# A change to a kernel

A Trainium2 kernel in raw Bass. Each change is traced through the code before it is run; then its result is given, and at the end why.

## The inputs

From the reference program:

~~~python
kernel_name = 'mk_adj_preln_d4_adj_128_38d3dd'
~~~

The reference program's inputs, by name, type and shape:

~~~text
x: float32 [64, 256, 128]
adj: float32 [256, 256]
L0_gnn_b_lin: float32 [256]
L0_gnn_a: float32 [256]
L1_gnn_Wi: float32 [128, 128]
L1_gnn_bi: float32 [128]
L1_gnn_We: float32 [256, 1]
L1_gnn_be: float32 [1]
L1_gnn_Wn: float32 [256, 128]
L1_gnn_bn: float32 [128]
L1_gnn_Wm: float32 [256, 128]
L1_gnn_bm: float32 [128]
L2_gnn_q: float32 [128, 128]
L2_gnn_k: float32 [128, 128]
L2_gnn_v: float32 [128, 128]
L3_gnn_w3_w: float32 [128, 256]
L3_gnn_w3_b: float32 [128]
L3_gnn_u3_w: float32 [128, 128]
L3_gnn_u3_b: float32 [128]
L3_gnn_w4_w: float32 [128, 256]
L3_gnn_w4_b: float32 [128]
L3_gnn_w5_w: float32 [128, 256]
L3_gnn_w5_b: float32 [128]
L3_gnn_u5_w: float32 [128, 128]
L3_gnn_u5_b: float32 [128]
~~~

## The kernel

This version passes the check below. Parts that the changes do not touch are left out, as marked.

~~~python
from contextlib import ExitStack
import concourse.bass as bass
from concourse import mybir
F32 = mybir.dt.float32
ALU = mybir.AluOpType
ACT = mybir.ActivationFunctionType
AXIS = mybir.AxisListType
P = 128
N = 256
NB = N // P
E = 256
EC = E // P
NEG_SLOPE0 = 0.2
MASK_ALPHA1 = 0.005
LN_EPS = 1e-5
STEPS = 5
LOGIT_BOUND2 = 8.0
GROUPS = 4
ROWS = P // GROUPS
LOTS_B = EC * ROWS
LOTS = 2 * LOTS_B
RING = 12
BLOCKS = GROUPS * NB
SIDES = 2
SIDE_BLOCKS = BLOCKS // SIDES
SIGNED = 3
SUMMED_EVERY, SUMMED_AT = 4, 1
SUMMED_ROWS = [row for row in range(ROWS) if row % SUMMED_EVERY == SUMMED_AT]
SUMMED_NODES = N // ROWS * len(SUMMED_ROWS)
FIRST_ROW = (30, 28)
SIGNED_FROM, SIGNED_TO = 5, 2
FIRST_SUMS = 1
LEAD = 3
POST = (dict(score=5, exp=6, transpose=11, copy=12, aggregate=15, tanh=17, residual=18),
        dict(score=5, exp=6, transpose=14, copy=16, aggregate=22, tanh=24, residual=25))
PRE = (dict(stats=36, factors=38, norm=40, transpose=45, copy=47, project=56, evacuate=59),
       dict(stats=31, factors=33, norm=35, transpose=39, copy=42, project=47, evacuate=50))
LN1 = dict(stats=20, factors=22, norm=23, transpose=28, copy=29)
L1 = dict(shift=24, project=32, exp=34, elu=35, edge_terms=40, edge_copy=42, source=43, tanh=44, mask=46, halves=47, aggregate=49, agg_copy=52, receive=56, recv_exp=58, recv_elu=59, out=61, residual=63)
LN2 = dict(stats=64, factors=66, norm=68, transpose=70, copy=72)
L2 = dict(project=78, copy=81, scores=86, tanh=89, exp=90, mask=93, aggregate=103, residual=106)
LN3 = dict(stats=107, factors=109, norm=111, transpose=115, copy=118)
L3_FROM, L3_PERIOD, L3_FIRST_MESSAGE, L3_FIRST_CANDIDATE = 118, 25, 115, 2
L3 = dict(message=0, copy=3, gates=5, reset=9, update=11, candidate=13, z_gate=15, tanh=16, state=19, transpose=21, out=22, back=23)
def layer3_lot(s, stage):
    return (L3_FROM + s * L3_PERIOD + L3[stage]) % LOTS
LOADS0, LOADS_REST = 3, 22
SETUP_REST = dict(vector_raw=12, transpose=14, vector_turned=20, product=24, vector_product=30, ready=34)
DVE_CONST_A_WIDE, DVE_CONST_ALL = 5, 9
DVE_REST_TURNED, DVE_REST_ALL = 6, 7
VECTOR_BLOCK, VECTOR_START, SCALAR_BLOCK, POOL_BLOCK, POOL_START, VECTOR_SUMMED, POOL_SIGNED = 2.67, 0.69, 3.57, 4.75, 0.1, 3.92, 5.43
AHEAD = 3
LARGEST = 3.4028234e38
VECTOR, POOL, SCALAR = range(3)
def group_half(n):
    return divmod(n, NB)
class Plan:
    def __init__(self, turn):
        self.turn, self.has_sums = turn, turn >= FIRST_SUMS
        self.entries = [self.side_entries(side) for side in range(SIDES)]
        self.lots_half = len(self.entries[0])
        self.without = [LOTS_B * (n + 1) // (LOTS_B - self.lots_half) - 1 for n in range(LOTS_B - self.lots_half)]
        self.lot_number = [sum(self.has_lot(n) for n in range(t)) for t in range(LOTS + 1)]
        self.lots_turn = self.lot_number[LOTS]
        self.sum_lots = [t for t in range(LOTS) if self.sum_blocks(t)]
        self.shares = self.share_blocks()
        self.spare = self.spare_blocks()
        self.pieces = [self.vector_pieces(t) for t in range(LOTS)]
    def side_entries(self, side):
        rows = [(FIRST_ROW[side] + n) % ROWS for n in range(ROWS)]
        summed = SUMMED_ROWS if self.has_sums else []
        return [(row, c, row in summed) for row in rows for c in range(EC) if not (row in summed and c)]
    def has_lot(self, t):
        return t % LOTS_B not in self.without
    def entry(self, t, n):
        return self.entries[n // SIDE_BLOCKS][self.lot_number[t] % self.lots_half]
    def last_lot(self, y):
        return max(t for t in range(y * LOTS_B, (y + 1) * LOTS_B) if self.has_lot(t))
    def sum_blocks(self, t):
        return [n for n in range(BLOCKS) if self.has_lot(t) and self.entry(t, n)[2]]
    def signed_blocks(self, t):
        made = []
        for order, k in enumerate(self.sum_lots):
            for place, n in enumerate(self.sum_blocks(k)):
                at = max(k - SIGNED_FROM + place * (SIGNED_FROM - SIGNED_TO) // (SIDE_BLOCKS - 1), k - k % LOTS_B)
                if at == t:
                    made.append((order, k, n, place))
        return made
    def stage_costs(self):
        vector, scalar, pool = [0.0] * LOTS, [0.0] * LOTS, [0.0] * LOTS
        def put(costs, table, at, **stages):
            for name, cost in stages.items():
                book(costs, at + table[name], cost)
        def book(costs, t, cost):
            costs[t % LOTS] += cost / 2
            costs[(t - AHEAD) % LOTS] += cost / 2
        for h in range(2):
            half = h * LOTS_B
            if self.turn or h:
                put(vector, POST[h], half, score=7, transpose=1.5, residual=3.4)
                put(scalar, POST[h], half, exp=8, copy=3, tanh=5)
            put(vector, PRE[h], half, stats=7.0)
            put(scalar, PRE[h], half, norm=7.7, copy=2.7, evacuate=32)
            put(pool, PRE[h], half, factors=12)
            if self.has_sums:
                book(pool, half, 11)
        if self.turn:
            for ln in (LN1, LN2, LN3):
                put(vector, ln, 0, stats=12.5)
                put(scalar, ln, 0, norm=15.4, copy=4.8)
                put(pool, ln, 0, factors=12)
            put(pool, L1, 0, shift=13, halves=13)
            put(vector, L1, 0, elu=10, source=8, mask=12, agg_copy=6, recv_elu=10, residual=6)
            put(scalar, L1, 0, exp=5.7, edge_copy=4.8, tanh=14.2, agg_copy=4.8, recv_exp=5.7)
            put(vector, L2, 0, mask=11.4, residual=11.8)
            put(scalar, L2, 0, copy=9.6, tanh=9.6, exp=9.5)
        for s in range(STEPS):
            for costs, stages in ((vector, dict(update=7, state=18, out=6 if s == STEPS - 1 else 0)),
                                  (scalar, dict(copy=4.8, reset=5.7, z_gate=5.7, tanh=5.7, back=4.8 if s < STEPS - 1 else 0))):
                for stage, cost in stages.items():
                    lot = layer3_lot(s, stage)
                    if self.turn >= (1 if lot >= L3_FIRST_MESSAGE else 2):
                        book(costs, lot, cost)
        return vector, scalar, pool
    def share_blocks(self):
        vector, scalar, pool = self.stage_costs()
        shares, v, s, q = [], 0.0, 0.0, 0.0
        for t in range(LOTS):
            sums = self.sum_blocks(t)
            plain = [n for n in range(BLOCKS) if n not in sums]
            def costs(share):
                d, g, a = share
                return (v + (VECTOR_START * (1 + d % 2) + d * VECTOR_BLOCK if d else 0.0), q + (POOL_START + g * POOL_BLOCK if g else 0.0), s + a * SCALAR_BLOCK)
            q += POOL_SIGNED * len(self.signed_blocks(t))
            if self.has_lot(t):
                v += len(sums) * VECTOR_SUMMED
                d, g, a = share = min(((d, len(plain) - d - a, a) for d in range(0 if sums else NB, len(plain), NB) for a in range(1, len(plain) + 1 - d)),
                                      key=lambda share: sorted(costs(share), reverse=True))
# ... lines 139 to 146 left out
    def spare_blocks(self):
        spare = [0] * LOTS
        for h in range(2):
            for at in (POST[h]["transpose"], PRE[h]["stats"], PRE[h]["stats"]):
                spare[h * LOTS_B + at] += 1
        for ln in (LN1, LN2, LN3):
            spare[ln["stats"]] += 2
        for at in (L1["elu"], L1["recv_elu"], L2["residual"]):
            spare[at] += 1
        for s in range(STEPS):
            spare[layer3_lot(s, "state")] += 2
        return spare
    def vector_pieces(self, t):
        sums = self.sum_blocks(t)
        plain = [n for n in self.shares[t][VECTOR] if n not in sums]
        pieces = []
        for side in range(SIDES):
            of_side = [n for n in plain if n // SIDE_BLOCKS == side]
            even = len(of_side) - len(of_side) % 2
            if even:
                pieces.append((of_side[0], of_side[0] + even))
            pieces += [(n, n + 1) for n in of_side[even:]]
        pieces += [(n, n + 1) for n in sums]
        held = []
        for _ in range(self.spare[t]):
            if len(pieces) > 1:
                held.insert(0, pieces.pop())
            elif pieces and pieces[0][1] - pieces[0][0] > 1:
                first, end = pieces.pop()
                middle = end - 2 if end - first > 2 else end - 1
                pieces.append((first, middle))
                held.insert(0, (middle, end))
        return pieces + held, len(pieces)
    def node(self, t, n):
        g, half = group_half(n)
        return half * P + g * ROWS + self.entry(t, n)[0]
    def signed_node(self, t, n):
        g, half = group_half(n)
        return (half * GROUPS + g) * len(SUMMED_ROWS) + SUMMED_ROWS.index(self.entry(t, n)[0])
PLANS = [Plan(turn) for turn in range(3)]
def plan_of(m):
    return PLANS[min(m, 2)]
def gnn_stack(nc, x, adj, L0_b, L0_a, L1_Wi, L1_bi, L1_We, L1_be, L1_Wn, L1_bn, L1_Wm, L1_bm, L2_q, L2_k, L2_v,
              L3_w3_w, L3_w3_b, L3_u3_w, L3_u3_b, L3_w4_w, L3_w4_b, L3_w5_w, L3_w5_b, L3_u5_w, L3_u5_b, out):
    BATCHES = x.shape[0]
    PAIRS = BATCHES // 2
    PLACE, ROUND, MADE = {}, {}, {}
    counts, number = {}, 0
    for m in range(PAIRS):
        plan = plan_of(m)
        for t in range(LOTS):
            if plan.has_lot(t):
# ... lines 199 to 206 left out
    class Turn:
        def __init__(self, m):
            self.m = m
            self.has_main = m < PAIRS
            self.has_post = [1 <= m <= PAIRS, self.has_main]
            self.has_l12 = 1 <= m <= PAIRS
            self.has_l3 = m >= 2
            self.pre_next = m < PAIRS - 1
            self.plan = plan_of(m)
        def at(self, per_turn, more):
            return per_turn * self.m + more
    def need(eng, sem, value):
        if value > 0:
            eng.wait_ge(sem, value)
    def run_turns(eng, body):
        for m in range(PAIRS + 2):
            body(Turn(m))
    with ExitStack() as ctx:
        def sb(name, shape):
            return ctx.enter_context(nc.sbuf_tensor(name, shape, F32))
        def bank(name):
            return ctx.enter_context(nc.psum_tensor(name, [P, 512], F32))
        def sem(name):
            return ctx.enter_context(nc.semaphore(name))
# ... lines 231 to 233 left out
        A = sb("A", [P, NB, N])
        AT = sb("AT", [P, NB, N])
# ... lines 236 to 252 left out
        be = sb("be", [P, 1])
        We_src = sb("We_src", [P, P])
# ... lines 255 to 262 left out
        G = sb("G", [P, P])
        W345 = sb("W345", [P, 3, P])
        qT, kT, u3T, u5T_half = (turned[:, n, :] for n in range(4))
        X0 = sb("X0", [P, 2, NB, P])
        H0 = sb("H0", [P, 2, NB, P])
        H0T = sb("H0T", [P, 2, N])
        U = sb("U", [P, 2, EC, N])
# ... lines 270 to 273 left out
        U_ceiling = sb("U_ceiling", [P, 2, SUMMED_NODES])
        signed = sb("signed", [P, SIGNED, SIDE_BLOCKS, N])
        W = sb("W", [P, 2, EC, N])
        ring = sb("ring", [P, RING, GROUPS, NB * N])
        st0 = sb("st0", [P, NB, 6])
        mv0 = sb("mv0", [P, NB, 2])
        var0 = sb("var0", [P, NB])
        rstd0 = sb("rstd0", [P, NB])
        minus_mean0 = sb("minus_mean0", [P, NB])
        shift0 = sb("shift0", [P, NB])
        neg_score = sb("neg_score", [P, NB, N])
        prob = neg_score
        probT = sb("probT", [P, NB, N])
        neg_max = sb("neg_max", [P, NB])
        row_sum = sb("row_sum", [P, NB])
        inv_sum = sb("inv_sum", [P, NB])
        half_inv = sb("half_inv", [P, NB])
        tanh0 = sb("tanh0", [P, NB, P])
        a_wide = tanh0
        X1 = sb("X1", [P, 4, P])
        X1_shifted = sb("X1_shifted", [P, 4, P])
        X2 = sb("X2", [P, 4, P])
        X3 = sb("X3", [P, 4, P])
        X3_held = sb("X3_held", [P, 4, P])
        OUT = sb("OUT", [P, 4, P])
        st = sb("st", [P, 3, 4, 6])
        mv = sb("mv", [P, 3, 4, 2])
        var = sb("var", [P, 3, 4])
        rstd = sb("rstd", [P, 3, 4])
        minus_mean = sb("minus_mean", [P, 3, 4])
        shift = sb("shift", [P, 3, 4])
        h1 = sb("h1", [P, 4, P])
        h1T = sb("h1T", [P, 2 * N])
        exp1 = sb("exp1", [P, 2 * N])
        xhT = sb("xhT", [P, 2 * N])
        xh = sb("xh", [P, 4, P])
        src_bias = sb("src_bias", [P, 4])
        edge = sb("edge", [P, 2, NB, N])
        edge_sum = sb("edge_sum", [P, 2 * N])
        aggT = sb("aggT", [P, 2 * N])
        selfT = sb("selfT", [P, 2 * N])
        HV = sb("HV", [P, 4, P + 1])
        weight2 = sb("weight2", [P, 2, NB, N])
        inv2 = sb("inv2", [P, 4])
        h2, h2T, exp1r, YT, recvT, logit2 = h1, h1T, exp1, exp1, aggT, edge
        raw3 = logit2[:].rearrange("p y r n -> p (y r n)")[:, 0:6 * P].rearrange("p (n k) -> p n k", n=3)
        raw2, rawu = (weight2[:, 0, n].rearrange("p (n k) -> p n k", n=2) for n in range(NB))
        maskT_tmp = weight2[:, 1]
        h3T = sb("h3T", [P, 2 * N])
        h3 = sb("h3", [P, 4, P])
        mT = sb("mT", [P, 2 * N])
        tr = sb("tr", [P, 2 * N])
        rh = sb("rh", [P, 2 * N])
        diff = sb("diff", [P, 2 * N])
        S = [bank("S0"), bank("S1")]
        W_bank = [bank("W0"), bank("W1")]
        W_scalar = side = [bank("V0"), bank("V1")]
        R0, R1 = bank("R0"), bank("R1")
        loaded = sem("loaded")
# ... lines 333 to 337 left out
        freed = [sem(f"freed{n}") for n in range(RING)]
# ... lines 339 to 354 left out
        edge_psum, src_ready, xh_ready, edge_tanh, edge_ready = (sem(n) for n in "edge_psum src_ready xh_ready edge_tanh edge_ready".split())
# ... lines 356 to 360 left out
        exp2_ready, weight2_ready, agg2_psum, inv2_ready, x3_ready = (sem(n) for n in "exp2_ready weight2_ready agg2_psum inv2_ready x3_ready".split())
# ... lines 362 to 366 left out
        def layer3_at(turn, t):
            pair = turn.m - 1 if t >= L3_FIRST_MESSAGE else turn.m - 2
            if t == L3_FIRST_MESSAGE:
                step, p = 0, L3["message"]
            else:
                step, p = divmod((t - L3_FROM) % LOTS, L3_PERIOD)
                if t in (L3_FIRST_CANDIDATE, L3_FIRST_CANDIDATE + 1):
                    p = {L3_FIRST_CANDIDATE: L3["candidate"], L3_FIRST_CANDIDATE + 1: L3["candidate"] - 1}[t]
                if step == 0 and p == L3["message"]:
                    step = STEPS
            return pair, step, (p if 0 <= pair < PAIRS and step < STEPS else None)
        def layer3_parts(pair, s):
            if pair < PAIRS - 1 or s == 0:
                return [(slice(0, 2 * N), slice(0, 2 * NB), R0, R1, STEPS * pair + s + 1, (STEPS - 1) * pair + s)]
            return [(slice(y * N, (y + 1) * N), slice(y * NB, (y + 1) * NB), (R0, S[0])[y], (R1, S[1])[y],
                     STEPS * pair + 2 * s + y, (STEPS - 1) * pair + (2 * s - 2 + y if s > 1 else 1)) for y in range(2)]
        def rows(ap):
            return ap.rearrange("p (r d) -> p r d", d=P)
        block = ctx.enter_context(nc.Block())
        @block.sync
        def _(sp):
            def load(dst, src, done=loaded_rest):
                sp.dma_start(dst, src, allow_slow_non_contiguous=True).then_inc(done, 16)
            sp.sem_inc(out_stored, 16)
            sp.dma_start(X0[:, 0], x_rows[0]).then_inc(x_loaded, 16)
            load(A[:], adj.rearrange("(r p) j -> p r j", p=P), loaded)
            load(a_col[:], L0_a.rearrange("(c p) -> p c", p=P), loaded)
# ... lines 394 to 410 left out
            def body(turn):
                for y in range(2):
                    if turn.has_main and (y == 0 or turn.pre_next):
# ... lines 414 to 416 left out
                        b = turn.at(2, y + 1)
                        sp.dma_start(X0[:, 1 - y], x_rows[b]).then_inc(x_loaded, 16)
                if turn.has_l3:
                    sp.wait_ge(out_ready, turn.at(1, -1))
# ... lines 421 to 431 left out
        def _(gp):
            gp.memset(ident[:], 0.0).then_inc(gp_const, 1)
            gp.wait_ge(gp_const, 1)
            gp.affine_select(out=ident[:], in_=ident[:], compare_op=ALU.not_equal, fill=1.0, base=0,
                             pattern=[[-1, P]], channel_multiplier=1).then_inc(gp_const, 1)
            gp.wait_ge(dve_const, 1)
            def factors(var_, minus_mean_, rstd_, shift_, width, sem_in, sem_rstd, sem_shift, value):
                gp.wait_ge(sem_in, value)
                gp.tensor_tensor(rstd_, var_, minus_half[:, 0:width], ALU.pow).then_inc(sem_rstd, 1)
                gp.wait_ge(sem_rstd, value)
                gp.tensor_tensor(shift_, minus_mean_, rstd_, ALU.mult).then_inc(sem_shift, 1)
            def pre(value):
                factors(var0[:], minus_mean0[:], rstd0[:], shift0[:], NB, pre_eps, pre_rstd, pre_shift, value)
            def norm(n, turn):
                factors(var[:, n], minus_mean[:, n], rstd[:, n], shift[:, n], 4, ln_eps[n], ln_rstd[n], ln_shift[n], turn.at(1, 0))
            def blocks(turn, t):
                y, p = divmod(t, LOTS_B)
                if p == 0:
                    gp.wait_ge(u_ready, turn.at(2, y + 1))
                    gp.wait_ge(w_ready, turn.at(2, y + 1))
                    if turn.plan.has_sums:
                        gp.tensor_scalar(U_floor[:, y], U_signed[:, y], sigma_limit[:], None, ALU.min)
                        gp.tensor_scalar(U_ceiling[:, y], U_signed[:, y], sigma_limit[:], None, ALU.max).then_inc(clamps_ready, 1)
                for order, k, n, at in turn.plan.signed_blocks(t):
                    number = len(turn.plan.sum_lots) * (turn.m - FIRST_SUMS) + order
                    if at == 0 and k == min(n for n in turn.plan.sum_lots if n >= y * LOTS_B):
                        gp.wait_ge(clamps_ready, turn.at(2, y + 1 - 2 * FIRST_SUMS))
                    if at == 0 and number >= SIGNED:
                        taken = divmod(number - SIGNED, len(turn.plan.sum_lots))
                        taken = taken[0] + FIRST_SUMS, turn.plan.sum_lots[taken[1]]
                        gp.wait_ge(by_dve[PLACE[taken]], MADE[(*taken, VECTOR)])
                    i = turn.plan.signed_node(k, n)
                    made = gp.tensor_scalar(signed[:, number % SIGNED, at], W_signed[:, y], U_ceiling[:, y, i:i + 1], U_floor[:, y, i:i + 1], ALU.min, ALU.max)
                    if at == SIDE_BLOCKS - 1:
                        made.then_inc(signed_ready, 1)
                if not turn.plan.shares[t][POOL]:
                    return
                place = PLACE[turn.m, t]
                need(gp, freed[place], ROUND[turn.m, t])
                for n in turn.plan.shares[t][POOL]:
                    g, half = group_half(n)
                    i, c = turn.plan.node(t, n), turn.plan.entry(t, n)[1]
                    last = gp.tensor_scalar(ring[:, place, g, half * N:(half + 1) * N], W[:, y, c], LARGEST,
                                            U[:, y, c, i:i + 1], ALU.min, ALU.max)
                last.then_inc(by_pool[place], 1)
            def layer1(t, turn):
                pair = turn.at(1, 0)
                if t == L1["shift"]:
                    if turn.m == 1:
                        gp.wait_ge(loaded_rest, 16 * LOADS_REST)
                        gp.wait_ge(dve_rest_const, DVE_REST_ALL)
                    need(gp, x2_ready, turn.at(1, -1))
                    gp.wait_ge(x1_ready, turn.at(2, 0))
                    gp.tensor_tensor(X1_shifted[:], X1[:], bm_half[:].unsqueeze(1).to_broadcast([P, 4, P]), ALU.add).then_inc(x1_shifted, 1)
                if t == L1["halves"]:
                    gp.wait_ge(edge_ready, pair)
                    gp.tensor_tensor(edge_sum[:].rearrange("p (y n) -> p y n", y=2), edge[:, :, 0], edge[:, :, 1], ALU.add).then_inc(edge_halves, 1)
            pre(1)
            def body(turn):
                for t in range(LOTS):
                    y, p = divmod(t, LOTS_B)
                    if turn.has_main:
                        blocks(turn, t)
                    if turn.has_l12:
                        layer1(t, turn)
                    if p == PRE[y]["factors"] and turn.has_main and (y == 0 or turn.pre_next):
                        pre(turn.at(2, y + 2))
                    for n, ln in enumerate((LN1, LN2, LN3)):
                        if t == ln["factors"] and turn.has_l12:
                            norm(n, turn)
            run_turns(gp, body)
        @block.vector
        def _(dve):
            def constant(ins, step, done=dve_const):
                ins.then_inc(done, 1)
                dve.wait_ge(done, step)
# ... lines 508 to 529 left out
            def setup_rest(t):
                if t == SETUP_REST["vector_raw"]:
# ... lines 532 to 538 left out
                    constant(dve.tensor_tensor(bias3[:, 2:3], cols[:, 4:5], cols[:, 6:7], ALU.add), 1, dve_rest_const)
                    constant(dve.tensor_scalar(bias3[:, 0:2], bias3[:, 0:2], 0.5, None, ALU.mult), 2, dve_rest_const)
                    constant(dve.tensor_scalar(maskT_tmp, AT[:], 0.0, -0.5 * MASK_ALPHA1, ALU.not_equal, ALU.mult), 3, dve_rest_const)
                    constant(dve.tensor_scalar(maskT_tmp, maskT_tmp, 0.5 * MASK_ALPHA1, None, ALU.add), 4, dve_rest_const)
                    dve.scalar_tensor_tensor(maskT[:], AT[:], 0.5, maskT_tmp, ALU.mult, ALU.add)
                if t == SETUP_REST["vector_turned"]:
                    dve.wait_ge(pe_rest_const, 1)
                    dve.tensor_copy(turned[:, 0:3], R1[:, 0:3 * P].rearrange("p (n k) -> p n k", n=3))
                    dve.tensor_scalar(turned[:, 3], R1[:, 3 * P:4 * P], 0.5, None, ALU.mult)
                    constant(dve.tensor_copy(W345[:], R0[:, 0:3 * P].rearrange("p (n k) -> p n k", n=3)), 5, dve_rest_const)
                    constant(dve.tensor_tensor(W345[:, 0], W345[:, 0], W345[:, 1], ALU.subtract), DVE_REST_TURNED, dve_rest_const)
                if t == SETUP_REST["vector_product"]:
                    dve.wait_ge(pe_rest_const, 2)
                    constant(dve.tensor_copy(G[:], R0[:, 0:P]), DVE_REST_ALL, dve_rest_const)
            lot = dict(pieces=[], done=0)
            def start_lot(turn, t):
                pieces, at_once = turn.plan.pieces[t]
                lot.update(turn=turn, t=t, pieces=pieces, done=0)
                need(dve, freed[PLACE[turn.m, t]], ROUND[turn.m, t])
                if t % LOTS_B == 0:
                    dve.wait_ge(w_ready, turn.at(2, t // LOTS_B + 1))
                while lot["done"] < at_once:
                    one_piece()
            def one_piece():
                if lot["done"] == len(lot["pieces"]):
                    return
                t = lot["t"]
                y, p = divmod(t, LOTS_B)
                turn = lot["turn"]
                place = PLACE[turn.m, t]
                first, end = lot["pieces"][lot["done"]]
                row, c, is_sum = turn.plan.entry(t, first)
                g, half = group_half(first)
                w = W_bank[y][:, c * N:(c + 1) * N]
                if is_sum:
                    number, at = len(turn.plan.sum_lots) * (turn.m - FIRST_SUMS) + turn.plan.sum_lots.index(t), first % SIDE_BLOCKS
                    if at == 0:
                        dve.wait_ge(signed_ready, number + 1)
# ... lines 577 to 592 left out
            def finish_lot():
                while lot["done"] < len(lot["pieces"]):
                    one_piece()
# ... lines 596 to 610 left out
            def post(p, y, value, lots_done):
                if p == POST[1 - y]["score"]:
                    dve.wait_ge(*lots_done)
                    need(dve, probT_psum, value - 1)
                    for r in range(NB):
                        last = dve.tensor_tensor_reduce(neg_score[:, r], S[y][:, r * N:(r + 1) * N], A[:, r], -1.0, LARGEST,
                                                        ALU.add, ALU.min, accum_out=neg_max[:, r:r + 1])
                    last.then_inc(max_ready, 1)
                if p == POST[1 - y]["transpose"]:
                    dve.wait_ge(prob_ready, value)
                    dve.reciprocal(inv_sum[:], row_sum[:]).then_inc(inv_ready, 1)
                    one_piece()
                    dve.wait_ge(inv_ready, value)
                    dve.tensor_scalar(half_inv[:], inv_sum[:], 0.5, None, ALU.mult).then_inc(half_inv_ready, 1)
                if p == POST[1 - y]["residual"]:
                    dve.wait_ge(tanh0_ready, value)
                    dve.scalar_tensor_tensor(X1[:, NB * y:NB * y + NB], tanh0[:], 0.5, X0[:, y], ALU.mult,
                                             ALU.add).then_inc(x1_ready, 1)
            def stats(t, ln, n, src, pair):
                if t == ln["stats"]:
                    for r in range(4):
                        last = dve.bn_stats(st[:, n, r], src[:, r])
                    last.then_inc(ln_stats[n], 1)
                    one_piece()
                    dve.wait_ge(ln_stats[n], pair)
                    for r in range(4):
                        last = dve.bn_aggr(mv[:, n, r], st[:, n, r])
                    last.then_inc(ln_mv[n], 1)
                    one_piece()
                    dve.wait_ge(ln_mv[n], pair)
                    dve.tensor_scalar(minus_mean[:, n], mv[:, n, :, 0], -1.0, None, ALU.mult)
                    dve.tensor_scalar(var[:, n], mv[:, n, :, 1], LN_EPS, None, ALU.add).then_inc(ln_eps[n], 1)
            def elu(bank_, bias, exp_, dst, sem_exp, sem_min, sem_out, turn):
                dve.wait_ge(sem_exp, turn.at(1, 0))
                dve.tensor_scalar(exp_[:], exp_[:], 1.0, 1.0, ALU.min, ALU.subtract).then_inc(sem_min, 1)
                one_piece()
                dve.wait_ge(sem_min, turn.at(1, 0))
                dve.scalar_tensor_tensor(dst[:], bank_[:], bias, exp_[:], ALU.add, ALU.max).then_inc(sem_out, 1)
            def layer1(t, turn):
                pair = turn.at(1, 0)
                if t == LN1["stats"]:
                    dve.wait_ge(x1_ready, turn.at(2, 0))
                stats(t, LN1, 0, X1, pair)
                if t == L1["elu"]:
                    elu(W_bank[1], cols[:, 0:1], exp1, xhT, xh_exp, xh_min, xhT_ready, turn)
                if t == L1["source"]:
                    dve.wait_ge(xh_ready, pair)
                    for n in range(4):
                        last = dve.tensor_tensor_reduce(exp1[:, n * P:(n + 1) * P], xh[:, n], We_src[:], 0.5, be[:],
                                                        ALU.mult, ALU.add, accum_out=src_bias[:, n:n + 1])
                    last.then_inc(src_ready, 1)
                if t == L1["mask"]:
                    dve.wait_ge(edge_tanh, pair)
                    for y in range(2):
                        last = dve.scalar_tensor_tensor(edge[:, y], edge[:, y], 1.0, maskT[:], ALU.add, ALU.mult)
                    last.then_inc(edge_ready, 1)
                if t == L1["agg_copy"]:
                    dve.wait_ge(agg1_psum, pair)
                    dve.tensor_tensor(selfT[:], xhT[:], S[1][:], ALU.mult).then_inc(selfT_ready, 1)
                if t == L1["recv_elu"]:
                    elu(S[1], cols[:, 1:2], exp1r, recvT, recv_exp, recv_min, recvT_ready, turn)
                if t == L1["residual"]:
                    dve.wait_ge(out1_psum, pair)
                    dve.wait_ge(x1_shifted, pair)
                    dve.tensor_tensor(X2[:], S[1][:].rearrange("p (r d) -> p r d", r=4), X1_shifted[:],
                                      ALU.add).then_inc(x2_ready, 1)
            def layer2(t, turn):
                pair = turn.at(1, 0)
                if t == LN2["stats"]:
                    dve.wait_ge(x2_ready, pair)
                stats(t, LN2, 1, X2, pair)
                if t == L2["mask"]:
                    dve.wait_ge(exp2_ready, pair)
                    dve.tensor_tensor(weight2[:], weight2[:], AT[:].unsqueeze(1).to_broadcast([P, 2, NB, N]),
                                      ALU.mult).then_inc(weight2_ready, 1)
                if t == L2["residual"]:
                    dve.wait_ge(agg2_psum, pair)
                    for y, bank_ in enumerate((S[0], W_bank[0])):
                        sums = bank_[:, 0:NB * (P + 1)].rearrange("p (r d) -> p r d", r=NB)
                        last = dve.reciprocal(inv2[:, NB * y:NB * y + NB], sums[:, :, P])
                    last.then_inc(inv2_ready, 1)
                    one_piece()
                    dve.wait_ge(inv2_ready, pair)
                    need(dve, x3_held, turn.at(16, -16))
                    for n in range(4):
                        bank_, r = (S[0], W_bank[0])[n // NB], n % NB
                        last = dve.scalar_tensor_tensor(X3[:, n], bank_[:, r * (P + 1):r * (P + 1) + P], inv2[:, n:n + 1],
                                                        X2[:, n], ALU.mult, ALU.add)
                    last.then_inc(x3_ready, 1)
            def layer3(t, turn):
                if turn.has_l12:
                    if t == LN3["stats"]:
                        dve.wait_ge(x3_ready, turn.at(1, 0))
                    stats(t, LN3, 2, X3, turn.at(1, 0))
                pair, s, p = layer3_at(turn, t)
                if p is None:
                    return
                for cols_, blocks_, messages, gates, step, _ in layer3_parts(pair, s):
                    if p == L3["update"]:
                        dve.wait_ge(tr_ready, step)
                        dve.scalar_tensor_tensor(rh[:, cols_], tr[:, cols_], 1.0, h3T[:, cols_], ALU.add, ALU.mult).then_inc(rh_ready, 1)
                    if p == L3["state"]:
                        dve.wait_ge(cand_ready, step)
                        dve.tensor_tensor(diff[:, cols_], messages[:, cols_], h3T[:, cols_], ALU.subtract).then_inc(diff_ready, 1)
                        one_piece()
                        dve.wait_ge(diff_ready, step)
                        dve.wait_ge(tz_ready, step)
                        dve.scalar_tensor_tensor(messages[:, cols_], gates[:, cols_], 1.0, diff[:, cols_], ALU.add,
                                                 ALU.mult).then_inc(gated_ready, 1)
                        one_piece()
                        dve.wait_ge(gated_ready, step)
                        dve.scalar_tensor_tensor(h3T[:, cols_], messages[:, cols_], 0.5, h3T[:, cols_], ALU.mult,
                                                 ALU.add).then_inc(state_ready, 1)
                    if p == L3["out"] and s == STEPS - 1:
                        dve.wait_ge(state_psum, step)
                        dve.wait_ge(out_stored, turn.at(32, -48))
                        dve.wait_ge(x3_held, 16 * (pair + 1))
                        dve.tensor_tensor(OUT[:, blocks_], rows(gates[:, cols_]), X3_held[:, blocks_], ALU.add).then_inc(out_ready, 1)
# ... lines 729 to 731 left out
            def half_done(turn, y):
                last = turn.m - 1 + y, plan_of(turn.m - 1 + y).last_lot(1 - y)
                return freed[PLACE[last]], ROUND[last] + 1
# ... lines 735 to 752 left out
        def _(act):
# ... lines 754 to 767 left out
            def pre(p, y, value):
# ... lines 769 to 773 left out
                if p == PRE[1 - y]["copy"]:
                    act.wait_ge(h0T_psum, value)
                    act.activation(H0T[:, y], side[y][:, 0:N], ACT.Copy).then_inc(h0T_ready, 1)
                if p == PRE[1 - y]["evacuate"]:
                    act.wait_ge(uw_psum, value)
# ... lines 779 to 786 left out
                    act.activation(W_signed[:, y], W_bank[y][:, N:2 * N], ACT.Identity, scale=sigma[:])
                    act.activation(W[:, y], W_bank[y][:].rearrange("p (c n) -> p c n", c=EC), ACT.Copy).then_inc(u_evacuated, 1)
                    act.wait_ge(u_evacuated, value)
                    act.activation(W_scalar[y][:], W_bank[y][:], ACT.Copy).then_inc(w_ready, 1)
            def post(p, y, value):
                if p == POST[1 - y]["exp"]:
                    act.wait_ge(max_ready, value)
                    for r in range(NB):
                        last = act.activation(prob[:, r], neg_score[:, r], ACT.Exp, bias=neg_max[:, r:r + 1], scale=-1.0,
                                              accum_out=row_sum[:, r:r + 1])
                    last.then_inc(prob_ready, 1)
                if p == POST[1 - y]["copy"]:
                    act.wait_ge(probT_psum, value)
                    act.activation(probT[:], side[y][:].rearrange("p (r i) -> p r i", r=NB), ACT.Copy).then_inc(probT_ready, 1)
                if p == POST[1 - y]["tanh"]:
                    act.wait_ge(attn_psum, value)
                    act.wait_ge(half_inv_ready, value)
                    for r in range(NB):
                        last = act.activation(tanh0[:, r], side[y][:, r * P:(r + 1) * P], ACT.Tanh, scale=half_inv[:, r:r + 1])
                    last.then_inc(tanh0_ready, 1)
            def norm(t, ln, n, src, dst, pair):
                if t == ln["norm"]:
                    act.wait_ge(ln_shift[n], pair)
                    for r in range(4):
                        last = act.activation(dst[:, r], src[:, r], ACT.Relu, bias=shift[:, n, r:r + 1], scale=rstd[:, n, r:r + 1])
                    last.then_inc(h_ready[n], 1)
            def layer1(t, turn):
                pair = turn.at(1, 0)
                norm(t, LN1, 0, X1, h1, pair)
                if t == LN1["copy"]:
                    act.wait_ge(hT_psum[0], pair)
                    act.activation(h1T[:], S[1][:], ACT.Copy).then_inc(hT_ready[0], 1)
                if t == L1["exp"]:
                    act.wait_ge(xh_psum, pair)
                    act.activation(exp1[:], W_bank[1][:], ACT.Exp, bias=cols[:, 0:1]).then_inc(xh_exp, 1)
                if t == L1["edge_copy"]:
                    act.wait_ge(edge_psum, pair)
                    act.activation(xh[:], W_bank[1][:].rearrange("p (r d) -> p r d", r=4), ACT.Copy).then_inc(xh_ready, 1)
                if t == L1["tanh"]:
                    act.wait_ge(src_ready, pair)
# ... lines 827 to 832 left out
                if t == L1["agg_copy"]:
                    act.wait_ge(agg1_psum, pair)
                    act.activation(aggT[:], W_bank[1][:], ACT.Copy).then_inc(aggT_ready, 1)
                if t == L1["recv_exp"]:
                    act.wait_ge(recv_psum, pair)
                    act.activation(exp1r[:], S[1][:], ACT.Exp, bias=cols[:, 1:2]).then_inc(recv_exp, 1)
            def layer2(t, turn):
                pair = turn.at(1, 0)
                norm(t, LN2, 1, X2, h2, pair)
                if t == LN2["copy"]:
                    act.wait_ge(hT_psum[1], pair)
                    act.activation(h2T[:], W_bank[0][:], ACT.Copy).then_inc(hT_ready[1], 1)
                if t == L2["copy"]:
                    act.wait_ge(y_psum, pair)
                    act.activation(YT[:], S[0][:], ACT.Copy).then_inc(yT_ready, 1)
                    act.activation(HV[:, :, 0:P], W_bank[0][:].rearrange("p (r d) -> p r d", r=4), ACT.Copy).then_inc(hv_ready, 1)
                if t == L2["tanh"]:
                    act.wait_ge(logit_psum, pair)
                    for y, bank_ in enumerate((S[0], W_bank[0])):
                        last = act.activation(logit2[:, y], bank_[:].rearrange("p (r n) -> p r n", r=NB), ACT.Tanh,
                                              scale=float(P) ** -0.5 / LOGIT_BOUND2)
                    last.then_inc(tanh2_ready, 1)
                if t == L2["exp"]:
                    act.wait_ge(tanh2_ready, pair)
                    act.activation(weight2[:], logit2[:], ACT.Exp, scale=LOGIT_BOUND2).then_inc(exp2_ready, 1)
            def layer3(t, turn):
                if turn.has_l12:
                    norm(t, LN3, 2, X3, h3, turn.at(1, 0))
                    if t == LN3["copy"]:
                        act.wait_ge(hT_psum[2], turn.at(1, 0))
                        act.activation(h3T[:], R1[:], ACT.Copy).then_inc(hT_ready[2], 1)
                pair, s, p = layer3_at(turn, t)
                if p is None:
                    return
                for cols_, blocks_, messages, gates, step, _ in layer3_parts(pair, s):
                    if p == L3["copy"]:
                        act.wait_ge(m_psum, step)
                        act.activation(mT[:, cols_], messages[:, cols_], ACT.Copy).then_inc(mT_ready, 1)
                    if p == L3["reset"]:
                        act.wait_ge(r_psum, step)
                        act.activation(tr[:, cols_], gates[:, cols_], ACT.Tanh, bias=bias3[:, 1:2], scale=0.5).then_inc(tr_ready, 1)
                    if p == L3["z_gate"]:
                        act.wait_ge(z_psum, step)
                        act.activation(gates[:, cols_], gates[:, cols_], ACT.Tanh, bias=bias3[:, 0:1], scale=0.5).then_inc(tz_ready, 1)
                    if p == L3["tanh"]:
                        act.wait_ge(cand_psum, step)
                        act.activation(messages[:, cols_], messages[:, cols_], ACT.Tanh, bias=bias3[:, 2:3]).then_inc(cand_ready, 1)
                    if p == L3["back"] and s < STEPS - 1:
                        act.wait_ge(state_psum, step)
                        act.activation(h3[:, blocks_], rows(gates[:, cols_]), ACT.Copy).then_inc(state_back, 1)
# ... lines 883 to 902 left out
        def _(pe):
            def mm(dst, lhsT, rhs, start=True, stop=True):
                return pe.matmul(dst, lhsT, rhs, start=start, stop=stop)
# ... lines 906 to 933 left out
            def lot(turn, t):
# ... lines 935 to 949 left out
                for g in range(GROUPS):
                    row, c, _ = turn.plan.entry(t, g * NB)
                    last = pe.matmul(S[y][g * ROWS:(g + 1) * ROWS, :], a_window[:, c, ROWS - 1 - row:2 * ROWS - 1 - row],
                                     ring[:, place, g], start=False, stop=t == turn.plan.last_lot(y), skip_group_check=True)
                last.then_inc(freed[place], 1)
            def pre(p, y, value, bank_read=None):
                if p == PRE[1 - y]["transpose"]:
# ... lines 957 to 968 left out
            def post(p, y, value):
# ... lines 970 to 975 left out
                if p == POST[1 - y]["aggregate"]:
# ... lines 977 to 980 left out
                    last.then_inc(attn_psum, 1)
            def turn_blocks(n, bank_):
                for r in range(4):
                    last = pe.transpose(bank_[:, r * P:(r + 1) * P], (h1, h2, h3)[n][:, r], ident[:])
                last.then_inc(hT_psum[n], 1)
            def layer1(t, turn):
# ... lines 987 to 990 left out
                if t == L1["project"]:
                    pe.wait_ge(hT_ready[0], pair)
                    mm(W_bank[1][:], Wi[:], h1T[:]).then_inc(xh_psum, 1)
                if t == L1["edge_terms"]:
                    pe.wait_ge(xhT_ready, pair)
                    mm(S[1][:], We_tgt_wide[:], xhT[:])
                    for n in range(4):
                        last = pe.transpose(W_bank[1][:, n * P:(n + 1) * P], xhT[:, n * P:(n + 1) * P], ident[:])
                    last.then_inc(edge_psum, 1)
                if t == L1["aggregate"]:
                    pe.wait_ge(xh_ready, pair)
                    pe.wait_ge(edge_ready, pair)
                    for y in range(2):
# ... lines 1004 to 1018 left out
            def layer2(t, turn):
# ... lines 1020 to 1023 left out
                if t == L2["project"]:
                    pe.wait_ge(hT_ready[1], pair)
                    pe.wait_ge(max_ready, turn.at(2, 1 if turn.has_main else 0))
                    mm(S[0][:], G[:], h2T[:])
                    for n in range(4):
# ... lines 1029 to 1038 left out
                if t == L2["aggregate"]:
                    pe.wait_ge(weight2_ready, pair)
                    for y, bank_ in enumerate((S[0], W_bank[0])):
                        for i in range(NB):
# ... lines 1043 to 1046 left out
            def layer3(t, turn):
                if t == LN3["transpose"] and turn.has_l12:
                    pe.wait_ge(h_ready[2], turn.at(1, 0))
                    need(pe, out_ready, turn.at(1, -1))
                    turn_blocks(2, R1)
                pair, s, p = layer3_at(turn, t)
                if p is None:
                    return
                for cols_, blocks_, messages, gates, step, back in layer3_parts(pair, s):
                    if p == L3["message"]:
                        if s == 0:
                            pe.wait_ge(h_ready[2], pair + 1)
                        else:
                            pe.wait_ge(state_back, back)
                        for n in range(blocks_.start, blocks_.stop, NB):
                            for r in range(NB):
                                last = mm(messages[:, n * P:(n + NB) * P], h3[:, n + r], AT[:, r], r == 0, r == NB - 1)
                        last.then_inc(m_psum, 1)
                    if p == L3["gates"]:
                        pe.wait_ge(mT_ready, step)
                        if s == 0:
                            pe.wait_ge(hT_ready[2], pair + 1)
                        mm(gates[:, cols_], W345[:, 1], mT[:, cols_], True, False)
                        mm(gates[:, cols_], u3T, h3T[:, cols_], False, True).then_inc(r_psum, 1)
                        mm(messages[:, cols_], W345[:, 2], mT[:, cols_], True, False)
                    if p == L3["candidate"]:
                        pe.wait_ge(tr_ready, step)
                        pe.matmul(gates[:, cols_], W345[:, 0], mT[:, cols_], start=False, stop=True,
                                  skip_group_check=True).then_inc(z_psum, 1)
                        pe.wait_ge(rh_ready, step)
                        mm(messages[:, cols_], u5T_half, rh[:, cols_], False, True).then_inc(cand_psum, 1)
                    if p == L3["transpose"]:
                        pe.wait_ge(state_ready, step)
                        pe.wait_ge(tz_ready, step)
                        for n in range(blocks_.start, blocks_.stop):
                            last = pe.transpose(gates[:, n * P:(n + 1) * P], h3T[:, n * P:(n + 1) * P], ident[:])
                        last.then_inc(state_psum, 1)
# ... lines 1084 to 1107 left out
_INS = ["x", "adj", "L0_gnn_b_lin", "L0_gnn_a", "L1_gnn_Wi", "L1_gnn_bi", "L1_gnn_We", "L1_gnn_be", "L1_gnn_Wn",
# ... lines 1109 to 1111 left out
def kernel(**inputs):
# ... lines 1113 to 1117 left out
    for name in _INS:
        a = np.ascontiguousarray(inputs[name])
        arrays[f"in_{name}"] = a
        args.append(nc.dram_tensor(f"in_{name}", a.shape, mybir.dt.from_np(a.dtype), kind="ExternalInput").ap())
    out = nc.dram_tensor("out", inputs["x"].shape, F32, kind="ExternalOutput").ap()
# ... lines 1123 to 1126 left out
~~~

## The check

Each version is built for the chip and then run in the instruction-level simulator with its race detector on. The run must end, and the outputs must be finite and agree with the reference within bounds. A version can fail by a data race, a semaphore race, a deadlock, NaN or inf, wrong values, a read of memory that it has not written, or a refusal by the build. The simulator fills memory that was never written with NaN and refuses most reads of bytes that still belong to an earlier tile.

## Change 1, to the kernel above

~~~diff
--- before.py
+++ after.py
@@ -48,7 +48,7 @@
 SETUP_REST = dict(vector_raw=12, transpose=14, vector_turned=20, product=24, vector_product=30, ready=34)
 DVE_CONST_A_WIDE, DVE_CONST_ALL = 5, 9
 DVE_REST_TURNED, DVE_REST_ALL = 6, 7
-VECTOR_BLOCK, VECTOR_START, SCALAR_BLOCK, POOL_BLOCK, POOL_START, VECTOR_SUMMED, POOL_SIGNED = 2.67, 0.69, 3.57, 4.75, 0.1, 3.92, 5.43
+VECTOR_BLOCK, VECTOR_START, SCALAR_BLOCK, POOL_BLOCK, POOL_START, VECTOR_SUMMED, POOL_SIGNED = 2.69, 0.8, 3.57, 4.52, 0.1, 3.95, 5.4
 AHEAD = 3
 LARGEST = 3.4028234e38
 VECTOR, POOL, SCALAR = range(3)
@@ -115,7 +115,7 @@
             put(vector, L2, 0, mask=11.4, residual=11.8)
             put(scalar, L2, 0, copy=9.6, tanh=9.6, exp=9.5)
         for s in range(STEPS):
-            for costs, stages in ((vector, dict(update=7, state=18, out=6 if s == STEPS - 1 else 0)),
+            for costs, stages in ((vector, dict(update=7, state=20.5, out=6 if s == STEPS - 1 else 0)),
                                   (scalar, dict(copy=4.8, reset=5.7, z_gate=5.7, tanh=5.7, back=4.8 if s < STEPS - 1 else 0))):
                 for stage, cost in stages.items():
                     lot = layer3_lot(s, stage)
@@ -177,6 +177,8 @@
                 pieces.append((first, middle))
                 held.insert(0, (middle, end))
         return pieces + held, len(pieces)
+    def sums_first(self, t):
+        return self.entry(t, self.pieces[t][0][0][0])[2]
     def node(self, t, n):
         g, half = group_half(n)
         return half * P + g * ROWS + self.entry(t, n)[0]
@@ -288,8 +290,7 @@
         row_sum = sb("row_sum", [P, NB])
         inv_sum = sb("inv_sum", [P, NB])
         half_inv = sb("half_inv", [P, NB])
-        tanh0 = sb("tanh0", [P, NB, P])
-        a_wide = tanh0
+        a_wide = sb("a_wide", [P, NB, P])
         X1 = sb("X1", [P, 4, P])
         X1_shifted = sb("X1_shifted", [P, 4, P])
         X2 = sb("X2", [P, 4, P])
@@ -315,8 +316,8 @@
         HV = sb("HV", [P, 4, P + 1])
         weight2 = sb("weight2", [P, 2, NB, N])
         inv2 = sb("inv2", [P, 4])
-        h2, h2T, exp1r, YT, recvT, logit2 = h1, h1T, exp1, exp1, aggT, edge
-        raw3 = logit2[:].rearrange("p y r n -> p (y r n)")[:, 0:6 * P].rearrange("p (n k) -> p n k", n=3)
+        h2, h2T, exp1r, YT, recvT = h1, h1T, exp1, exp1, aggT
+        raw3 = edge[:].rearrange("p y r n -> p (y r n)")[:, 0:6 * P].rearrange("p (n k) -> p n k", n=3)
         raw2, rawu = (weight2[:, 0, n].rearrange("p (n k) -> p n k", n=2) for n in range(NB))
         maskT_tmp = weight2[:, 1]
         h3T = sb("h3T", [P, 2 * N])
@@ -460,6 +461,8 @@
                         taken = divmod(number - SIGNED, len(turn.plan.sum_lots))
                         taken = taken[0] + FIRST_SUMS, turn.plan.sum_lots[taken[1]]
                         gp.wait_ge(by_dve[PLACE[taken]], MADE[(*taken, VECTOR)])
+                    if at == SIDE_BLOCKS - 1:
+                        need(gp, freed[PLACE[turn.m, k]], ROUND[turn.m, k])
                     i = turn.plan.signed_node(k, n)
                     made = gp.tensor_scalar(signed[:, number % SIGNED, at], W_signed[:, y], U_ceiling[:, y, i:i + 1], U_floor[:, y, i:i + 1], ALU.min, ALU.max)
                     if at == SIDE_BLOCKS - 1:
@@ -554,7 +557,8 @@
             def start_lot(turn, t):
                 pieces, at_once = turn.plan.pieces[t]
                 lot.update(turn=turn, t=t, pieces=pieces, done=0)
-                need(dve, freed[PLACE[turn.m, t]], ROUND[turn.m, t])
+                if not turn.plan.sums_first(t):
+                    need(dve, freed[PLACE[turn.m, t]], ROUND[turn.m, t])
                 if t % LOTS_B == 0:
                     dve.wait_ge(w_ready, turn.at(2, t // LOTS_B + 1))
                 while lot["done"] < at_once:
@@ -624,7 +628,7 @@
                     dve.tensor_scalar(half_inv[:], inv_sum[:], 0.5, None, ALU.mult).then_inc(half_inv_ready, 1)
                 if p == POST[1 - y]["residual"]:
                     dve.wait_ge(tanh0_ready, value)
-                    dve.scalar_tensor_tensor(X1[:, NB * y:NB * y + NB], tanh0[:], 0.5, X0[:, y], ALU.mult,
+                    dve.scalar_tensor_tensor(X1[:, NB * y:NB * y + NB], side[y][:, 0:NB * P].rearrange("p (r d) -> p r d", r=NB), 0.5, X0[:, y], ALU.mult,
                                              ALU.add).then_inc(x1_ready, 1)
             def stats(t, ln, n, src, pair):
                 if t == ln["stats"]:
@@ -654,9 +658,9 @@
                 if t == L1["elu"]:
                     elu(W_bank[1], cols[:, 0:1], exp1, xhT, xh_exp, xh_min, xhT_ready, turn)
                 if t == L1["source"]:
-                    dve.wait_ge(xh_ready, pair)
+                    dve.wait_ge(edge_psum, pair)
                     for n in range(4):
-                        last = dve.tensor_tensor_reduce(exp1[:, n * P:(n + 1) * P], xh[:, n], We_src[:], 0.5, be[:],
+                        last = dve.tensor_tensor_reduce(exp1[:, n * P:(n + 1) * P], W_bank[1][:, n * P:(n + 1) * P], We_src[:], 0.5, be[:],
                                                         ALU.mult, ALU.add, accum_out=src_bias[:, n:n + 1])
                     last.then_inc(src_ready, 1)
                 if t == L1["mask"]:
@@ -681,8 +685,9 @@
                 stats(t, LN2, 1, X2, pair)
                 if t == L2["mask"]:
                     dve.wait_ge(exp2_ready, pair)
-                    dve.tensor_tensor(weight2[:], weight2[:], AT[:].unsqueeze(1).to_broadcast([P, 2, NB, N]),
-                                      ALU.mult).then_inc(weight2_ready, 1)
+                    for y, bank_ in enumerate((S[0], W_bank[0])):
+                        last = dve.tensor_tensor(weight2[:, y], bank_[:].rearrange("p (r n) -> p r n", r=NB), AT[:], ALU.mult)
+                    last.then_inc(weight2_ready, 1)
                 if t == L2["residual"]:
                     dve.wait_ge(agg2_psum, pair)
                     for y, bank_ in enumerate((S[0], W_bank[0])):
@@ -802,7 +807,7 @@
                     act.wait_ge(attn_psum, value)
                     act.wait_ge(half_inv_ready, value)
                     for r in range(NB):
-                        last = act.activation(tanh0[:, r], side[y][:, r * P:(r + 1) * P], ACT.Tanh, scale=half_inv[:, r:r + 1])
+                        last = act.activation(side[y][:, r * P:(r + 1) * P], side[y][:, r * P:(r + 1) * P], ACT.Tanh, scale=half_inv[:, r:r + 1])
                     last.then_inc(tanh0_ready, 1)
             def norm(t, ln, n, src, dst, pair):
                 if t == ln["norm"]:
@@ -849,12 +854,14 @@
                 if t == L2["tanh"]:
                     act.wait_ge(logit_psum, pair)
                     for y, bank_ in enumerate((S[0], W_bank[0])):
-                        last = act.activation(logit2[:, y], bank_[:].rearrange("p (r n) -> p r n", r=NB), ACT.Tanh,
+                        last = act.activation(bank_[:], bank_[:], ACT.Tanh,
                                               scale=float(P) ** -0.5 / LOGIT_BOUND2)
                     last.then_inc(tanh2_ready, 1)
                 if t == L2["exp"]:
                     act.wait_ge(tanh2_ready, pair)
-                    act.activation(weight2[:], logit2[:], ACT.Exp, scale=LOGIT_BOUND2).then_inc(exp2_ready, 1)
+                    for bank_ in (S[0], W_bank[0]):
+                        last = act.activation(bank_[:], bank_[:], ACT.Exp, scale=LOGIT_BOUND2)
+                    last.then_inc(exp2_ready, 1)
             def layer3(t, turn):
                 if turn.has_l12:
                     norm(t, LN3, 2, X3, h3, turn.at(1, 0))
~~~

### Trace

1. The diff, hunk by hunk.
 - Cost constants and `state=20.5`: these feed `share_blocks`, so they change only which engine makes which block.
 - `sums_first`: a new Plan method over `pieces`.
 - `tanh0` is removed and `a_wide` becomes its own [P, NB, P] buffer.
 - The `logit2` alias of `edge` goes, and `raw3` names `edge` directly.
 - Pool gains a `freed[...]` wait before the last signed block of lot k; DVE's `start_lot` skips its own wait when `sums_first`.
 - The attention tanh is written in place in `side[y]` (V0/V1), and DVE's residual reads that bank.
 - L1 `source`: DVE waits `edge_psum` instead of `xh_ready` and reads `W_bank[1]` instead of `xh`.
 - L2: tanh and exp run in place in S[0] and `W_bank[0]`; DVE's mask reads the banks and writes `weight2`.

2. Shares. `d` starts at NB when a lot has no sums and at 0 otherwise, so a lot has at least two plain vector blocks or some sum blocks. Can `self.pieces[t][0][0][0]` index an empty list? For an existing lot it cannot: the holding loop pops only while `len(pieces) > 1` or splits the last piece, and the list is `pieces + held`. `PLACE` exists only for existing lots. The body of `share_blocks` is partly left out; the printed range settles this point.

3. Does DVE write a ring slot that PE still reads? `pieces` puts plain blocks before sums, and holding keeps that order, so `sums_first` means that every piece is a sum. The first then has `first % SIDE_BLOCKS == 0`, which reaches `dve.wait_ge(signed_ready, number + 1)`. Pool raises `signed_ready` on the block with `at == SIDE_BLOCKS - 1`, and directly ahead of that block now stands `need(gp, freed[PLACE[turn.m, k]], ROUND[turn.m, k])`. The chain PE `freed`, Pool, `signed_ready`, DVE carries the old wait. The DVE write itself is in left-out lines, after the printed wait.

4. Can the new Pool wait deadlock? With LOTS_B = 64 the last signed block of lot k is placed at about lot k-2, or at the half's start if that is later. The slot's former user is 12 existing lots earlier, at k-12 or before. Pool's program has already produced its share of that lot, and the L1 and LN stages that PE meets up to there rely on Pool stages from earlier lots. For lots near a half's start, Pool has passed `u_ready` and `w_ready` already. PE's exact interleaving in `lot` is left out; the printed lines show no cycle. ROUND 0 is skipped by `need`.

5. `a_wide` takes exactly the 1 KiB per partition that `tanh0` had, so space does not grow. `raw3` keeps the same bytes under the name `edge`.

6. `side[y]` as tanh storage. ACT waits `attn_psum` and `half_inv_ready`, then overwrites columns 0:256 in fp32, which the Trainium skill's PSUM page allows. DVE waits `tanh0_ready`, and its other tensor, `X0`, is in SBUF, so only one tensor input is in PSUM. Could PE's next transpose into `side[y]` overtake the DVE read? For y=0 the residual is at p=25 and DVE's stats at p=31 feed `pre_eps`, Pool factors, ACT norm, and the transpose at p=39. For y=1 the sequence is 18, 36, 45. Those stats follow the residual on the FIFO vector queue. PE's own wait lines in `pre` are left out, but the data chain runs that way. ACT uses this bank for blocks only after the next evacuation. Nothing printed breaks it.

7. L2 in place. PE raises `logit_psum`; ACT applies tanh to S[0] and `W_bank[0]`, raises `tanh2_ready`, waits for it, applies exp in place and raises `exp2_ready`. DVE waits and computes `weight2[:, y]` from one PSUM bank and `AT`, which is legal. At lots 86 to 103 the main lots belong to half 1 and use S[1] and `W_bank[1]`. PE's aggregate at 103 waits `weight2_ready`, after DVE's reads, before it overwrites these banks. The next `W_bank[0]` projection is at 64 + 47 = 111, beyond the residual at 106. These banks have one user at a time. Setup's raw data in `weight2` was consumed before `DVE_REST_ALL`.

8. L1 `source`, first trip, m=1, pair=1. PE transposes into `W_bank[1]` and raises `edge_psum` to 1. At lot 42 ACT has `act.wait_ge(edge_psum, pair)`, then `act.activation(xh[:], W_bank[1][:]...)`. At lot 43 DVE has `dve.wait_ge(edge_psum, pair)`, then four `tensor_tensor_reduce` reading `W_bank[1][:, n * P:(n + 1) * P]`. Before, `xh_ready` put DVE after ACT and in SBUF. What orders the two readers now? Both leave on the same PE increment, and lot numbers on two engines are not an order. Between `edge_psum` and `src_ready`, no printed semaphore from ACT's copy reaches DVE, nor the reverse.

9. Do two reads matter? Values would not suffer on ordinary memory, but the Trainium skill's PSUM page says that two engines on one bank and quadrant at once raise `PSUM_COLLISION`, ScalarE read against VectorE read included, with wrong data returned. Both accesses span all 128 partitions of W1. The kernel elsewhere keeps the engines apart: ACT copies `W_bank[y]` into `W_scalar[y]`, giving ACT its own bank beside DVE's. The same pairing recurs at pair 2 and at the last pair, since each trip has the same two waits.

10. Is the later overwrite closed? PE's aggregate waits `xh_ready` (ACT has read) and `edge_ready` (DVE's mask, after `source`). So write-after-read on W1 is ordered; only the two concurrent readers are not. ACT's tanh waits `src_ready`, so `src_bias` is ordered too.

11. Weighing. The ring handoff, the `side` bank and the L2 banks each have a printed chain. The one pair without an order is ACT's `xh` copy against DVE's `source` on `W_bank[1]`, which arises from the first L1 pass onward. The forecast is a PSUM bank conflict reported as a data race, with doubt because both accesses are reads and a detector that counts only writes would let them through.

Verdict before the run: it fails with a data race (chance of passing: 45 in 100).

### Result

The version failed with a data race.

~~~text
PsumBankConflict: PSUM bank conflict (core 0): DVE READ(W1) and the earlier Activation READ(W1) both use PSUM bank 3, partitions 0-31, and nothing orders them: the earlier instruction is Activation instruction #501 and engine DVE is only synchronized with Activation instructions through #487.
Prior Instruction I-32883 : ACT Activation wait:S[edge_psum]>=1 out=[dt.float32@xh_set:[[512, 128], [1, 512]]] in=[dt.float32@W1_set:[[512, 128], [1, 512]], 0, 1, 0] func=ActivationFunctionType.Copy  update:S[xh_ready]++1
Current Instruction I-16662 : DVE TENSOR_TENSOR_REDUCE wait:S[edge_psum]>=1 out=[dt.float32@exp1_set:[[512, 128], [1, 128]], dt.float32@src_bias_set:[[4, 128], [1, 1]]] in=[dt.float32@W1_set:[[512, 128], [1, 128]], dt.float32@We_src_set:[[128, 128], [1, 128]], dt.float32@be_set:[[1, 128], [1, 1]], 0.5] isa_opcode=174 verify=True op_name=TENSOR_TENSOR_REDUCE rd1_en=True subdim=0 shape=CustomDveShape.TTSS imm2=0.0 row=2 perf_max=0 stateful=False 
~~~

## Trying a fix

Step 8 found this fault: DVE's TENSOR_TENSOR_REDUCE and Activation #501 both read W1, bank 3, after `edge_psum` reaches 1, while DVE knows Activation only through #487. Waiting for `xh_ready` in `source` supplies the missing order and keeps the PSUM operand.

~~~diff
--- before.py
+++ after.py
@@ -659,5 +659,5 @@
                     elu(W_bank[1], cols[:, 0:1], exp1, xhT, xh_exp, xh_min, xhT_ready, turn)
                 if t == L1["source"]:
-                    dve.wait_ge(edge_psum, pair)
+                    dve.wait_ge(xh_ready, pair)
                     for n in range(4):
                         last = dve.tensor_tensor_reduce(exp1[:, n * P:(n + 1) * P], W_bank[1][:, n * P:(n + 1) * P], We_src[:], 0.5, be[:],
~~~

ACT raises `xh_ready` on completing its bank read, so DVE's four reads follow it; that wait also covers the PE transposes. PE's aggregate still waits for `edge_ready` before overwriting the bank. The wait existed before the change, with the same count, so no new deadlock should arise. The remaining risk is a hidden fault in the in-place V banks, the L2 banks or the moved ring wait; their printed chains hold, so passing is likely. Chance of passing: 87 in 100.

The patched version passed the check.

The run confirms that DVE's wait on `xh_ready` orders the two bank reads, and the rest of the change passed with it; the patched version was not run on a chip. The patch cures the fault and keeps the PSUM operand. It gives up the overlap of ACT's `xh` copy with DVE's `source` reads. The in-place V and L2 banks and the moved ring wait were not tested alone, so none is proven separately.

## Why change 1 failed

The deciding rule comes from the Trainium skill's PSUM page: two engines may not access one bank and quadrant at once, reads against reads included.

Before the change, DVE waited on `xh_ready` and read `xh` from SBUF, so neither the order nor the bank was in question.

On a chip the same page reports `PSUM_COLLISION` and wrong data when such reads overlap. That overlap on a chip is not run here.

The trace in hindsight. The forecast was right. Steps 8 and 9 decided it, and both hold.

The recounted numbers hold: SIDE_BLOCKS is 4, so the last signed block falls at k-5+3 = k-2, unless the half's start is later, and 64 + 47 = 111.

The result settles the doubt in step 11 that the detector might count only writes: it names two READs. Steps 2, 3, 4 and 6 leaned partly on left-out lines of `share_blocks`, `one_piece`, `lot` and `pre`. The patched version differs from the failing one only in this wait, so its run met no fault in the ring handoff, the `side` bank or the L2 banks in the simulator.

To carry over. When a read moves from an SBUF copy to the PSUM bank that the copy came from, check that some chain of waits still puts one engine's access to that bank and quadrant after the completion of the other's, in either direction. A wait on the bank's producer that both readers share does not order them against each other.
